# A change to a kernel

A Trainium2 kernel in raw Bass. Each change is traced through the code before it is run; then its result is given, and at the end why.

## The inputs

From the reference program:

~~~python
kernel_name = 'mk_conv_preact_d2_conv_nchw256_718ce3'
~~~

The reference program's inputs, by name, type and shape:

~~~text
x: float32 [4, 256, 64, 64]
L0_conv_w_off: float32 [27, 256, 3, 3]
L0_conv_b_off: float32 [27]
L0_conv_w_conv: float32 [256, 256, 3, 3]
L1_conv_w1: float32 [256, 256, 3, 3]
L1_conv_gamma1: float32 [256]
L1_conv_beta1: float32 [256]
L1_conv_w2: float32 [256, 256, 3, 3]
L1_conv_gamma2: float32 [256]
L1_conv_beta2: float32 [256]
~~~

## The kernel

This version passes the check below. Parts that the changes do not touch are left out, as marked.

~~~python
def build(nc, x, w_off, b_off, w_conv, w1, w2, bn_params, ident, group_avg, sel_hl, base, out):
    import concourse.bass as bass
    from concourse import mybir
    from contextlib import ExitStack
    F32, F32R, BF16, I32 = mybir.dt.float32, mybir.dt.float32r, mybir.dt.bfloat16, mybir.dt.int32
    ALU, ACT, AX = mybir.AluOpType, mybir.ActivationFunctionType, mybir.AxisListType
    ds = bass.ds
    NB, C, H, W = 4, 256, 64, 64
    CT = C // 128
    TAPS = 9
    RC = 8
    PX = RC * W
    NR = H // RC
# ... lines 14 to 20 stand in the diff
    tbl = [nc.dram_tensor(f"quads{b}", (QP, QP, 4, C), F32).ap() for b in range(NB)]
    x1_d = nc.dram_tensor("x1", (NB, C, H, W), F32).ap()
    h1_d = nc.dram_tensor("h1", (NB, C, H, W), F32).ap()
    def rows_of(t, b, r0, n):
        v = t.rearrange("b (t c) h w -> b c t h w", c=128)
        return v[ds(b, 1), :, :, ds(r0, n), :].rearrange("b c t h w -> (b c) t (h w)")
    def flat(ap):
        return ap.rearrange("p t h w -> p t (h w)")
    outer = ExitStack()
    names = ExitStack()
    def sem(n):
        return names.enter_context(nc.semaphore(n))
    def need(eng, s, v):
        if not isinstance(v, int) or v > 0:
            eng.wait_ge(s, v)
    s_held = sem("held")
    def hold(eng, s, v):
        if isinstance(v, int) and v <= 0:
            return
        eng.wait_ge(s, v)
        eng.sem_inc(s_held, 1)
    def sb(stack, n, shape, dt=F32):
        return stack.enter_context(nc.sbuf_tensor(n, shape, dt))
# ... lines 44 to 50 stand in the diff
        class Chunk:
            def __init__(self, b, r, r_half, p, first, last):
                self.b, self.r, self.p, self.first, self.last = b, r, p, first, last
                self.n, self.half = b * NR + r, b * (NR // 2) + r_half
# ... lines 55 to 60 stand in the diff
                emit(2 * j + 1, j, 1, False, False)
                emit(2 * j + 2, j + 1, 0, False, False)
            emit(NR - 1, NR // 2 - 1, 1, False, True)
        one = ExitStack()
        with one:
            G = sb(one, "G", [128, RING, 4 * C])
# ... lines 67 to 73 stand in the diff
            pf = sb(one, "pf", [128, 2, 2, CT, 10, W + 2], F32R)
            yT = sb(one, "yT", [128, PT, C])
            om_c = sb(one, "om_c", [64, PX])
            om = sb(one, "om", [128, PT, 27])
# ... lines 78 to 80 left out
            mk = sb(one, "mk", [128, 3, PT * TAPS])
# ... lines 82 to 85 left out
            xres = sb(one, "xres", [128, 2, CT, PX])
            x1c = sb(one, "x1c", [128, CT, PX])
            h1c = sb(one, "h1c", [128, CT, PX])
            idn = sb(one, "idn", [128, 128])
            gavg = sb(one, "gavg", [128, 128])
# ... lines 91 to 103 stand in the diff
            wmm = sb(one, "wmm", [2, 4])
            wall = sb(one, "wall", [128, 8])
            psA = ps(one, "psA", [128, 512])
            psX = ps(one, "psX", [128, 512])
# ... lines 108 to 124 stand in the diff
            s_gnst, s_gnmm, s_gnv, s_gnsq, s_gnok = sem("gn_moments"), sem("gn_group_sums"), sem("gn_var"), sem("gn_sqrt"), sem("gn_ready")
            s_gch, s_gsum = sem("gn_step"), sem("gn_aggregated")
            CREDIT = 2
            o_load = [sem(f"o_x_loaded{i}") for i in range(2)]
            o_y, o_hi, o_split, o_conv = sem("o_y_ready"), sem("o_hi_ready"), sem("o_split_ready"), sem("o_conv_done")
            o_tr, o_yt, o_tw = sem("o_y_transposed"), sem("o_yT_ready"), sem("o_table_written")
            o_omc, o_om, o_sig, o_ix, o_idx = sem("o_om_evacuated"), sem("o_om_turned"), sem("o_om_ready"), sem("o_index_step"), sem("o_index_ready")
            d_pick, d_qpick = sem("d_weights_picked"), sem("d_rows_picked")
            d_g = [sem(f"d_gathered{i}") for i in range(RING)]
            d_m0, d_mac, d_tr, d_st, d_conv = sem("d_first_corner"), sem("d_mac_done"), sem("d_transposed"), sem("d_st_ready"), sem("d_conv_done")
            d_xl = [sem(f"d_xres_loaded{i}") for i in range(2)]
            d_x1, d_stat, d_store = sem("d_x1_ready"), sem("d_stats_done"), sem("d_x1_stored")
# ... lines 137 to 157 stand in the diff
            def _(sp):
                for dst, src in ((idn[:], ident), (gavg[:], group_avg), (selhl[:], sel_hl),
                                 (base_s[:].rearrange("p r i -> p (r i)"), base.rearrange("p r i -> p (r i)")),
                                 (raw_off, w_off.rearrange("(t c) k j -> c t k j", c=128)),
                                 (gb[:], bn_params)):
# ... lines 163 to 218 stand in the diff
                            for dy in range(2):
                                for dx in range(2):
                                    dst = tbl[o.b][ds(o.r * RC + h + 1 - dy, PT, step=2), 1 - dx:1 - dx + W, 2 * dy + dx, :]
                                    sp.dma_start(dst.rearrange("t x c -> x t c"),
                                                 yT[64 * h:64 * h + 64, :, :]).then_inc(o_tw, 16)
# ... lines 224 to 230 left out
            def _(pool):
                pool.memset(ones[:], 1.0).then_inc(s_zero, 1)
                pool.memset(boff[:], 0.0).then_inc(s_zero, 1)
                pool.memset(xf[:], 0.0).then_inc(s_zero, 1)
# ... lines 235 to 244 stand in the diff
                    pool.tensor_copy(quad_c[:, d.p, :], quad[:, ds(d.r, 1), :].rearrange("p r i -> p (r i)")).then_inc(d_qpick, 1)
                    hold(pool, d_qpick, d.n + 1)
                    for i in range(NG):
                        if i % PT == RING % PT:
                            hold(pool, d_tr, TAPS * d.n + (i - RING) // PT + 1 + CREDIT)
                        pool.indirect_dma_start(
                            out=G[:, i % RING, :], out_offset=None, in_=tbl[d.b].rearrange("y x q c -> (y x) (q c)"),
                            in_offset=bass.IndirectOffsetOnAxis(ap=quad_c[:, d.p, i:i + 1], axis=0)).then_inc(d_g[i % RING], 16)
                schedule(pool, emit)
            @block.scalar
# ... lines 255 to 315 stand in the diff
                    act.activation(ST[:, k % 3], psT[:], ACT.Copy).then_inc(d_st, 1)
                for free in (f_h, d_m0):
                    act.sem_inc(free, CREDIT)
                schedule(act, emit)
            @block.vector
            def _(dve):
                count = [0]
                def step(ins):
# ... lines 324 to 329 stand in the diff
                step(dve.tensor_copy(woff[:, :, :, 0:27], raw_off))
# ... lines 331 to 337 stand in the diff
                    step(dve.tensor_reduce(wst[:, 2:3], raw, AX.X, ALU.min))
                    dve.tensor_scalar(wst[:, 2:3], wst[:, 2:3], -1.0, None, ALU.mult).then_inc(s_wtr, 1)
                    dve.wait_ge(s_wrd, 2 * m + 1)
# ... lines 341 to 348 left out
                    step(dve.tensor_scalar(wall[:, 4:5], wall[:, 4:5], 1.0 / 3.0, None, ALU.mult))
                    step(dve.tensor_tensor(wall[:, 5:6], wall[:, 2:3], wall[:, 4:5], ALU.add))
# ... lines 351 to 389 stand in the diff
                    rows = slice(c.top, c.top + c.rows)
                    for t in range(CT):
# ... lines 392 to 402 left out
                def finish_deform(b, r, n, p, half):
                    dve.wait_ge(d_conv, TAPS * (n + 1))
                    dve.wait_ge(d_xl[p], 16 * (half + 1))
                    need(dve, d_store, 16 * n)
                    dve.tensor_tensor(x1c[:], psD[:], xres[:, p], ALU.add).then_inc(d_x1, 1)
                    need(dve, d_x1, n + 1 + CREDIT)
# ... lines 409 to 421 stand in the diff
                        ins.then_inc(o_ix, 1)
                        c0[0] = c0[0] + 1
# ... lines 424 to 442 left out
                    for q in range(4):
                        ins = dve.tensor_tensor(kt(w4[:, q, :]), kt(mk[:, 1 + q // 2, :]), yx((P, Lf)[q % 2], 1), ALU.mult)
                    go(ins)
                    go(dve.scalar_tensor_tensor(kt(mk[:, 1, :]), yx(Fl, 0), float(QP), yx(Fl, 1), ALU.mult, ALU.add))
# ... lines 447 to 453 stand in the diff
                        dve.tensor_copy(wts_c[:, d.p, :], wts[:, ds(d.r, 1), :].rearrange("p r i -> p (r i)")).then_inc(d_pick, 1)
                        dve.wait_ge(d_pick, d.n + 1)
                    for k in range(TAPS):
                        if d:
                            for q in range(1, 4):
                                for t in range(PT):
# ... lines 460 to 514 stand in the diff
                        for t in range(CT):
                            for part in range(2):
                                ins = pe.matmul(acc[:, oc, :].rearrange("p (h w) -> p h w", h=RC), w[:, t, tap, oc * m:(oc + 1) * m],
                                                pad[:, c.p, part, t, dy:dy + RC, dx:dx + W],
                                                start=(first and t == 0 and part == 0), stop=(last and t == CT - 1 and part == 1))
                    return ins
                def deform_tap(d, k):
# ... lines 522 to 524 left out
                    for oc in range(CT):
                        for t in range(CT):
# ... lines 527 to 536 stand in the diff
                            for t in range(PT):
                                for c in range(CT):
                                    ins = pe.transpose(psT[:, c, t * 128:(t + 1) * 128],
                                                       G[:, (PT * k + t) % RING, c * 128:(c + 1) * 128], idn[:])
                            ins.then_inc(d_tr, 1)
                            if k > 0:
                                deform_tap(d, k - 1)
# ... lines 544 to 576 stand in the diff
        two = ExitStack()
        names2 = ExitStack()
        with two, names2:
# ... lines 580 to 586 stand in the diff
            XN = 2 * CT * 10 * W
            xg = flat_work[:, 0:XN].rearrange("p (q t h w) -> p q t h w", q=2, t=CT, h=10)
            bn2_stats = sb(two, "bn2_stats", [128, CT, NCH, 6])
            mv2 = sb(two, "mv2", [128, CT, 2])
            sq = sb(two, "sq", [128, CT])
# ... lines 592 to 598 stand in the diff
            e_lh = [sem2(f"e_h1_loaded{i}") for i in range(4)]
            e_st = [sem2(f"e_out_stored{i}") for i in range(4)]
            e_r1, e_mac, e_r2, e_sum = (sem2(n) for n in ("e_relu1", "e_mixed", "e_relu2", "e_out_ready"))
# ... lines 602 to 608 left out
                def emit(c):
                    hold(sp, g_split, c.n - 1 + CR)
                    sp.dma_start(flat(xg[:, c.p, :, c.top:c.top + c.rows, :]), rows_of(h1_d, c.b, c.y0, c.rows)).then_inc(g_load[c.p], 16)
# ... lines 612 to 626 left out
                def emit(c):
                    hold(pool, g_hi, c.n + 1)
                    rows = slice(c.top, c.top + c.rows)
                    if c.first or c.last:
                        edge = 0 if c.first else 9
                        for t in range(CT):
                            pool.memset(pg[:, c.p, 1, t, edge, 1:W + 1].bitcast(F32), 0.0)
                            pool.memset(pg[:, c.p, 0, t, edge, 1:W + 1].bitcast(F32), 0.0)
                    for t in range(CT):
                        i = pool.tensor_tensor(pg[:, c.p, 1, t, rows, 1:W + 1], xg[:, c.p, t, rows, :],
                                               pg[:, c.p, 0, t, rows, 1:W + 1].bitcast(F32), ALU.subtract)
                    i.then_inc(g_split, 1)
# ... lines 639 to 653 left out
                def emit(c):
                    act.wait_ge(g_load[c.p], 16 * (c.half + 1))
                    act.wait_ge(g_conv, c.n - 1 + CR)
                    rows = slice(c.top, c.top + c.rows)
                    for t in range(CT):
                        act.activation(pg[:, c.p, 0, t, rows, 1:W + 1], xg[:, c.p, t, rows, :], ACT.Relu,
                                       bias=bias_b[:, 0, t:t + 1], scale=scale_b[:, 0, t:t + 1])
                    for t in range(CT):
                        i = act.activation(xg[:, c.p, t, rows, :], xg[:, c.p, t, rows, :], ACT.Relu,
                                           bias=bias_b[:, 0, t:t + 1], scale=scale_b[:, 0, t:t + 1])
                    i.then_inc(g_hi, 1)
# ... lines 665 to 687 left out
            def _(dve):
                def batch_norm(m, stats):
# ... lines 690 to 696 left out
                    dve.wait_ge(g_bch, 4 * m + 2)
                    dve.tensor_tensor(scale_b[:, m, :], sq[:], gb[:, 2 * m, :], ALU.mult).then_inc(g_bch, 1)
                    dve.wait_ge(g_bch, 4 * m + 3)
                    dve.tensor_tensor(bias_b[:, m, :], mv2[:, :, 0], scale_b[:, m, :], ALU.mult).then_inc(g_bch, 1)
# ... lines 701 to 707 stand in the diff
                    dve.tensor_copy(dst, psG[:, c.p]).then_inc(g_h, 1)
                    for t in range(CT):
                        i = dve.bn_stats(bn2_stats[:, t, ds(c.n, 1), :].rearrange("p r s -> p (r s)"), psG[:, c.p, t, :])
                    i.then_inc(g_stat, 1)
# ... lines 712 to 717 left out
                with dve.Fori(0, NCH // 4) as j:
# ... lines 719 to 730 left out
                        mix(u)
                        add_x1(u - 1)
# ... lines 733 to 739 stand in the diff
                    for tap in range(TAPS):
                        dy, dx = tap // 3, tap % 3
# ... lines 742 to 748 stand in the diff
                    i.then_inc(g_conv, 1)
                pe.sem_inc(g_conv, CR)
# ... lines 751 to 770 left out
    ins = {"x": np.asarray(x), "w_off": by_input(L0_conv_w_off), "b_off": np.asarray(L0_conv_b_off),
           "w_conv": by_input(L0_conv_w_conv), "w1": by_input(L1_conv_w1), "w2": by_input(L1_conv_w2),
           "bn_params": params, "ident": eye, "group_avg": group, "sel_hl": sel, "base": grid}
# ... lines 774 to 779 left out
~~~

## The check

Each version is built for the chip and then run in the instruction-level simulator with its race detector on. The run must end, and the outputs must be finite and agree with the reference within bounds. A version can fail by a data race, a semaphore race, a deadlock, NaN or inf, wrong values, a read of memory that it has not written, or a refusal by the build. The simulator fills memory that was never written with NaN and refuses most reads of bytes that still belong to an earlier tile. The race detector takes semaphore waits and drains, with what follows from them, as order. Queue order serves between TensorE's matmuls and transposes, except in the row-tile case below; on another engine it does not order a compute instruction's write after an earlier compute instruction's read, whatever the distance. It also counts as data races, when nothing orders them, two engines on one PSUM bank and 32-partition quadrant, reads included; two matmuls from different row tiles of one tiling mode into one bank and quadrant; and two Pool instructions in which different Q7 cores both read or both write the same 16 partitions, the cores being counted from each operand's start partition. A wait on an engine's compute instruction covers its earlier compute instructions. Most reads of SBUF or PSUM bytes last written under another tensor's name are refused, padding included.

## Change 1, to the kernel above

~~~diff
--- before.py
+++ after.py
@@ -14,7 +14,7 @@
     NCH = NB * NR
     PT = PX // 128
     NG = TAPS * PT
-    RING = 9
+    RING = 12
     QP = 65
     NW = CT * TAPS * C
     EPS = 1e-5
@@ -44,7 +44,7 @@
     def ps(stack, n, shape, dt=F32):
         return stack.enter_context(nc.psum_tensor(n, shape, dt))
     with outer, names:
-        q2b = sb(outer, "q2b", [128, CT, TAPS, C], BF16)
+        qw = sb(outer, "qw", [128, CT, TAPS, C], F32R)
         bn1_stats = sb(outer, "bn1_stats", [128, CT, NCH, 6])
         gb = sb(outer, "gb", [128, 4, CT])
         eps_t = sb(outer, "eps_t", [128, 1])
@@ -55,6 +55,8 @@
                 self.top = 1 if first else 0
                 self.rows = 10 - (1 if first else 0) - (1 if last else 0)
                 self.y0 = r * RC - (0 if first else 1)
+            def before(self):
+                return Chunk(self.b, self.r - 1, self.half - self.b * (NR // 2) - (1 - self.p), 1 - self.p, False, False)
         def walk(eng, emit):
             emit(0, 0, 0, True, False)
             with eng.Fori(0, NR // 2 - 1) as j:
@@ -67,7 +69,6 @@
             ST = sb(one, "ST", [128, 3, CT, PX])
             wconv = sb(one, "wconv", [128, CT, TAPS, C])
             woff = sb(one, "woff", [128, CT, TAPS, 64], F32R)
-            q1 = sb(one, "q1", [128, CT, TAPS, C], F32R)
             xo = sb(one, "xo", [128, 2, CT, 10, W])
             xf = sb(one, "xf", [128, 2, CT, 10, W])
             po = sb(one, "po", [128, 2, 2, CT, 10, W + 2], F32R)
@@ -91,13 +92,14 @@
             selhl = sb(one, "selhl", [64, 27])
             boff = sb(one, "boff", [64, 1])
             ones = sb(one, "ones", [128, 128])
-            st0 = sb(one, "st0", [128, NB, CT, NR, 6])
+            xz = sb(one, "xz", [128, 2, CT, PX])
+            st0 = sb(one, "st0", [128, CT, NR, 6])
             st1 = sb(one, "st1", [128, CT, NR, 6])
-            mv = sb(one, "mv", [128, NB * CT, 2])
-            gm = sb(one, "gm", [128, NB * CT, 2])
-            gsq = sb(one, "gsq", [128, NB * CT])
-            sc0 = sb(one, "sc0", [128, NB, CT])
-            bi0 = sb(one, "bi0", [128, NB, CT])
+            mv = sb(one, "mv", [128, CT, 2])
+            gm = sb(one, "gm", [128, CT, 2])
+            gsq = sb(one, "gsq", [128, CT])
+            sc0 = sb(one, "sc0", [128, CT])
+            bi0 = sb(one, "bi0", [128, CT])
             sc1 = sb(one, "sc1", [128, CT])
             bi1 = sb(one, "bi1", [128, CT])
             wst = sb(one, "wst", [128, 4])
@@ -108,17 +110,17 @@
             psT = ps(one, "psT", [128, CT, PX])
             psD = ps(one, "psD", [128, CT, PX])
             psF = ps(one, "psF", [128, CT, PX])
-            ps_yT, ps_om, ps_gn, ps_w = psX[:, 0:C], psX[:, 256:256 + PT * 27], psX[:, 384:400], psX[:, 404:412]
+            ps_yT, ps_om, ps_gn = psX[:, 0:C], psX[:, 256:256 + PT * 27], psX[:, 384:384 + 2 * CT]
+            ps_w_row, ps_w = psD[0:2, 0, 0:128], psD[:, 1, 0:8]
             stage = G[:, 0:5, :].rearrange("p s c -> p (s c)")[:, 0:NW]
-            stage_g = G[:, 5:9, :].rearrange("p s c -> p (s c)")
+            tmpq = G[:, 5:10, :].rearrange("p s c -> p (s c)")[:, 0:NW]
             raw_off = ST[:, 0, :, :].rearrange("p t x -> p (t x)")[:, 0:CT * TAPS * 27].rearrange(
                 "p (t k j) -> p t k j", t=CT, k=TAPS)
-            tmpq = wconv[:, :, :, :].rearrange("p t k o -> p (t k o)")
             zero_sb = xf[:, 0, :, :, :].rearrange("p t h w -> p (t h w)")[:, 0:2 * C]
             s_const, s_zero, s_edge, s_wraw = sem("const_loaded"), sem("zeros_set"), sem("edges_written"), sem("wraw_loaded")
             s_wconv = sem("wconv_loaded")
-            s_sx = [sem(f"stat_x_loaded{i}") for i in range(2)]
-            s_sxd = sem("stat_x_done")
+            z_load = [sem(f"z_x_loaded{i}") for i in range(2)]
+            z_stat = sem("z_stats_done")
             s_init = sem("init_steps")
             s_tern, s_wtr, s_wrd, s_wbc = sem("ternary_done"), sem("w_transposed"), sem("w_reduced"), sem("w_broadcast")
             s_woff = sem("woff_split")
@@ -137,21 +139,14 @@
             f_load = [sem(f"f_x1_loaded{i}") for i in range(2)]
             f_y, f_hi, f_split, f_conv = sem("f_y_ready"), sem("f_hi_ready"), sem("f_split_ready"), sem("f_conv_done")
             f_h, f_stat, f_store = sem("f_h1_ready"), sem("f_stats_done"), sem("f_h1_stored")
-            def schedule(eng, emit, tail=None):
-                def slot(s, do_o, do_d, do_f):
+            def schedule(eng, emit):
+                for s in range(-2, NB + 1):
                     def at(r, rh, p, first, last):
-                        c = lambda b: Chunk(b, r, rh, p, first, last)
-                        emit(s, c(s + 1) if do_o else None, c(s) if do_d else None, c(s - 1) if do_f else None)
+                        emit(s, *(Chunk(b, r, rh, p, first, last) if 0 <= b < NB else None for b in (s + 2, s + 1, s, s - 1)))
                     walk(eng, at)
-                slot(-1, True, False, False)
-                slot(0, True, True, False)
-                for s in range(1, NB - 1):
-                    slot(s, True, True, True)
-                slot(NB - 1, False, True, True)
-                slot(NB, False, False, True)
-            NSX = NB * NR
-            O_TAPS = {2: [0, 1], 3: [2, 3], 4: [4, 5], 5: [6, 7], 6: [8]}
-            F_TAPS = {4: [0, 1], 5: [2, 3], 6: [4, 5], 7: [6, 7], 8: [8]}
+            O_TAPS = {1: [0, 1], 2: [2, 3], 3: [4], 4: [5, 6], 5: [7], 6: [8]}
+            F_TAPS = {2: [0], 3: [1, 2], 4: [3], 5: [4, 5], 6: [6], 7: [7, 8]}
+            NORMS = [(0, 0), (0, 1), (0, 2), (1, 0), (0, 3), (1, 1), (1, 2), (1, 3)]
             IXS = 13
             block = one.enter_context(nc.Block())
             @block.sync
@@ -163,56 +158,57 @@
                     sp.dma_start(dst, src).then_inc(s_const, 16)
                 sp.wait_ge(s_zero, 2)
                 sp.dma_start(boff[0:27, :], b_off.rearrange("(a o) -> a o", o=1)).then_inc(s_const, 16)
-                xs = x.rearrange("b (t c) (r h) w -> b r c t (h w)", c=128, h=RC)
-                for i in range(2):
-                    sp.dma_start(stage_g[:, i * 1024:(i + 1) * 1024].rearrange("p (t x) -> p t x", t=CT),
-                                 xs[0, i]).then_inc(s_sx[i], 16)
-                sp.dma_start(stage, w1.rearrange("(t c) k o -> c t (k o)", c=128)).then_inc(s_wraw, 16)
-                for n in range(2, NSX):
-                    sp.wait_ge(s_sxd, n - 1)
-                    sp.dma_start(stage_g[:, (n % 2) * 1024:(n % 2 + 1) * 1024].rearrange("p (t x) -> p t x", t=CT),
-                                 xs[n // NR, n % NR]).then_inc(s_sx[n % 2], 16)
-                edges = 0
-                sp.wait_ge(s_zero, 6)
-                for dsts in ([tbl[b][y, :, 2 * q:2 * q + 2, :].rearrange("x q c -> x (q c)")
-                              for b in range(NB) for y, q in ((0, 0), (QP - 1, 1))],
-                             [tbl[b][:, xx, q, :] for b in range(NB) for xx, q in ((0, 0), (0, 2), (QP - 1, 1), (QP - 1, 3))]):
-                    need(sp, s_edge, 16 * edges)
-                    for d in dsts:
+                sp.sem_inc(f_store, CREDIT)
+                sp.wait_ge(z_stat, CREDIT)
+                def load_z(z):
+                    hold(sp, z_stat, z.n - 1 + CREDIT)
+                    sp.dma_start(xz[:, z.p], rows_of(x, z.b, z.r * RC, RC)).then_inc(z_load[z.p], 16)
+                def one_time_loads():
+                    sp.dma_start(stage, w1.rearrange("(t c) k o -> c t (k o)", c=128)).then_inc(s_wraw, 16)
+                    sp.dma_start(wconv[:].rearrange("p t k o -> p t (k o)"),
+                                 w_conv.rearrange("(t c) k o -> c t (k o)", c=128)).then_inc(s_wconv, 16)
+                    table_border()
+                def table_border():
+                    sp.wait_ge(s_zero, 6)
+                    rows = [tbl[b][y, :, 2 * q:2 * q + 2, :].rearrange("x q c -> x (q c)") for b in range(NB) for y, q in ((0, 0), (QP - 1, 1))]
+                    cols = [tbl[b][:, xx, q, :] for b in range(NB) for xx, q in ((0, 0), (0, 2), (QP - 1, 1), (QP - 1, 3))]
+                    for d in rows:
                         sp.dma_start(d, zero_sb[0:QP, 0:d.shape[1]]).then_inc(s_edge, 16)
-                        edges += 1
-                sp.wait_ge(s_edge, 16 * edges)
-                sp.wait_ge(s_tern, 1)
-                sp.dma_start(stage, w2.rearrange("(t c) k o -> c t (k o)", c=128)).then_inc(s_wraw, 16)
-                sp.wait_ge(s_tern, 2)
-                sp.dma_start(wconv[:].rearrange("p t k o -> p t (k o)"),
-                             w_conv.rearrange("(t c) k o -> c t (k o)", c=128)).then_inc(s_wconv, 16)
-                sp.sem_inc(f_store, CREDIT)
+                    sp.wait_ge(s_edge, 16 * len(rows))
+                    for d in cols:
+                        sp.dma_start(d, zero_sb[0:QP, 0:d.shape[1]]).then_inc(s_edge, 16)
                 def store_x1(b, r, n):
                     hold(sp, d_x1, n + 1 + CREDIT)
                     sp.dma_start(rows_of(x1_d, b, r * RC, RC), x1c[:]).then_inc(d_store, 16)
-                def emit(s, o, d, f):
-                    if d:
-                        hold(sp, d_x1, d.n - 1 + CREDIT)
-                        sp.dma_start(xres[:, d.p], rows_of(x, d.b, d.r * RC, RC)).then_inc(d_xl[d.p], 16)
+                def load_f(f):
+                    hold(sp, f_split, f.n - 1 + CREDIT)
+                    sp.dma_start(flat(xf[:, f.p, :, f.top:f.top + f.rows, :]),
+                                 rows_of(x1_d, f.b, f.y0, f.rows)).then_inc(f_load[f.p], 16)
+                def emit(s, z, o, d, f):
                     if o:
+                        if s == -1 and o.first:
+                            one_time_loads()
                         hold(sp, o_split, o.n - 1 + CREDIT)
                         hold(sp, o_tr, PT * (o.n - 1) + CREDIT)
                         sp.dma_start(flat(xo[:, o.p, :, o.top:o.top + o.rows, :]),
                                      rows_of(x, o.b, o.y0, o.rows)).then_inc(o_load[o.p], 16)
-                    if d and not (isinstance(d.n, int) and d.n == 0):
-                        if d.first:
-                            store_x1(d.b - 1, NR - 1, d.n - 1)
-                        else:
-                            store_x1(d.b, d.r - 1, d.n - 1)
-                    if f:
-                        if f.first and isinstance(s, int) and s == NB:
-                            store_x1(NB - 1, NR - 1, NCH - 1)
-                        if f.first:
-                            hold(sp, d_store, 16 * (f.n + NR))
-                        hold(sp, f_split, f.n - 1 + CREDIT)
-                        sp.dma_start(flat(xf[:, f.p, :, f.top:f.top + f.rows, :]),
-                                     rows_of(x1_d, f.b, f.y0, f.rows)).then_inc(f_load[f.p], 16)
+                    if f and not f.first:
+                        load_f(f)
+                    if d:
+                        hold(sp, d_x1, d.n - 1 + CREDIT)
+                        sp.dma_start(xres[:, d.p], rows_of(x, d.b, d.r * RC, RC)).then_inc(d_xl[d.p], 16)
+                    if z:
+                        load_z(z)
+                    if d and not d.first:
+                        store_x1(d.b, d.r - 1, d.n - 1)
+                    if f and f.first:
+                        if s == 1:
+                            sp.wait_ge(s_edge, 16 * 6 * NB)
+                        store_x1(s - 1, NR - 1, f.n + NR - 1)
+                        hold(sp, d_store, 16 * (f.n + NR))
+                        load_f(f)
+                        if s == NB:
+                            sp.dma_start(stage, w2.rearrange("(t c) k o -> c t (k o)", c=128)).then_inc(s_wraw, 16)
                     if o:
                         hold(sp, o_yt, PT * (o.n + 1))
                         for h in range(2):
@@ -235,10 +231,13 @@
                 pool.memset(po[:].bitcast(F32), 0.0).then_inc(s_zero, 1)
                 pool.memset(pf[:].bitcast(F32), 0.0).then_inc(s_zero, 1)
                 pool.memset(eps_t[:], EPS).then_inc(s_zero, 1)
-                def emit(s, o, d, f):
+                def emit(s, z, o, d, f):
                     if not d:
                         return
                     if d.first:
+                        if s == 0:
+                            pool.wait_ge(s_tern, 1)
+                            pool.wait_ge(s_edge, 16 * 6 * NB)
                         hold(pool, o_tw, 128 * (d.n + NR))
                     hold(pool, o_idx, d.n + 1)
                     hold(pool, d_tr, TAPS * (d.n - 1) + CREDIT)
@@ -255,61 +254,70 @@
             def _(act):
                 act.wait_ge(s_zero, 6)
                 act.wait_ge(s_woff, 1)
-                act.wait_ge(s_gnv, 1)
-                act.activation(gsq[:], gsq[:], ACT.Sqrt, bias=eps_t[:, 0:1]).then_inc(s_gnsq, 1)
-                act.wait_ge(s_gnok, 1)
                 act.wait_ge(s_const, 112)
-                act.wait_ge(s_edge, 384)
-                def emit(s, o, d, f):
+                def group_sqrt(norm):
+                    act.wait_ge(s_gnv, NORMS.index(norm) + 1)
+                    act.activation(gsq[:], gsq[:], ACT.Sqrt, bias=eps_t[:, 0:1]).then_inc(s_gnsq, 1)
+                def om_evac(o):
+                    act.wait_ge(o_conv, o.n + 1 + CREDIT)
+                    act.activation(om_c[:], psA[0:64, :], ACT.Identity, bias=boff[:, 0:1], scale=1.0).then_inc(o_omc, 1)
+                def om_turned(o):
+                    act.wait_ge(o_om, o.n + 1)
+                    need(act, o_idx, o.n)
+                    act.activation(om[:].rearrange("p t j -> p (t j)"), ps_om, ACT.Copy).then_inc(o_sig, 1)
+                    act.activation(mk[:, 0, :].rearrange("p (t k) -> p t k", t=PT),
+                                   ps_om.rearrange("p (t j) -> p t j", t=PT)[:, :, 18:27], ACT.Sigmoid).then_inc(o_sig, 1)
+                def emit(s, z, o, d, f):
                     for k in range(TAPS):
                         if f and f.first and k == 1:
-                            act.wait_ge(s_gnv, f.b + 2)
-                            act.activation(gsq[:, 0:CT], gsq[:, 0:CT], ACT.Sqrt, bias=eps_t[:, 0:1]).then_inc(s_gnsq, 1)
+                            group_sqrt((1, f.b))
                         if d:
                             if k == 0:
                                 act.wait_ge(d_pick, d.n + 1)
                             for t in range(PT):
                                 i = PT * k + t
-                                act.wait_ge(d_g[i % RING], 16 * (4 * d.n + i // RING + 1))
+                                act.wait_ge(d_g[i % RING], 16 * (NG // RING * d.n + i // RING + 1))
                                 g = G[:, i % RING, 0:C]
                                 act.activation(g, g, ACT.Copy, scale=wts_c[:, d.p, i:i + 1]).then_inc(d_m0, 1)
                             if k > 0:
                                 st_evac(d, k - 1)
-                        if o and k == 1:
+                        if o and k == 0:
                             hold(act, o_load[o.p], 16 * (o.half + 1))
+                            if o.first:
+                                act.wait_ge(s_gnok, NORMS.index((0, o.b)) + 1)
                             for t in range(CT):
                                 v = xo[:, o.p, t, o.top:o.top + o.rows, :]
-                                i = act.activation(v, v, ACT.Identity, bias=bi0[:, ds(o.b, 1), t], scale=sc0[:, ds(o.b, 1), t])
+                                i = act.activation(v, v, ACT.Identity, bias=bi0[:, t:t + 1], scale=sc0[:, t:t + 1])
                             i.then_inc(o_y, 1)
-                        if o and 4 <= k < 4 + PT:
-                            need(act, o_tr, PT * o.n + k - 3 + CREDIT)
-                            if k == 4:
+                            if not o.first:
+                                om_evac(o.before())
+                        if o and k == 2 and not o.first:
+                            om_turned(o.before())
+                        if o and 3 <= k < 3 + PT:
+                            act.wait_ge(o_tr, PT * o.n + k - 2 + CREDIT)
+                            if k == 3:
                                 need(act, o_tw, 128 * o.n)
-                            act.activation(yT[:, k - 4, :], ps_yT, ACT.Copy).then_inc(o_yt, 1)
-                        if f and k == 3:
+                            act.activation(yT[:, k - 3, :], ps_yT, ACT.Copy).then_inc(o_yt, 1)
+                        if f and k == 1:
                             if f.first:
-                                act.wait_ge(s_gnok, f.b + 2)
-                            act.wait_ge(f_load[f.p], 16 * (f.half + 1))
+                                act.wait_ge(s_gnok, NORMS.index((1, f.b)) + 1)
+                            hold(act, f_load[f.p], 16 * (f.half + 1))
                             for t in range(CT):
                                 v = xf[:, f.p, t, f.top:f.top + f.rows, :]
                                 i = act.activation(v, v, ACT.Identity, bias=bi1[:, t:t + 1], scale=sc1[:, t:t + 1])
                             i.then_inc(f_y, 1)
-                    if o:
-                        need(act, o_conv, o.n + 1 + CREDIT)
-                        act.activation(om_c[:], psA[0:64, :], ACT.Identity, bias=boff[:, 0:1], scale=1.0).then_inc(o_omc, 1)
+                        if f and k == 8:
+                            act.wait_ge(f_conv, f.n + 1 + CREDIT)
+                            act.wait_ge(f_store, 16 * f.n + CREDIT)
+                            act.wait_ge(f_stat, f.n + CREDIT)
+                            act.activation(h1c[:], psF[:], ACT.Copy).then_inc(f_h, 1)
                     if d:
                         st_evac(d, TAPS - 1)
-                    if f:
-                        act.wait_ge(f_conv, f.n + 1 + CREDIT)
-                        act.wait_ge(f_store, 16 * f.n + CREDIT)
-                        act.wait_ge(f_stat, f.n + CREDIT)
-                        act.activation(h1c[:], psF[:], ACT.Copy).then_inc(f_h, 1)
-                    if o:
-                        act.wait_ge(o_om, o.n + 1)
-                        need(act, o_idx, o.n)
-                        act.activation(om[:].rearrange("p t j -> p (t j)"), ps_om, ACT.Copy).then_inc(o_sig, 1)
-                        act.activation(mk[:, 0, :].rearrange("p (t k) -> p t k", t=PT),
-                                       ps_om.rearrange("p (t j) -> p t j", t=PT)[:, :, 18:27], ACT.Sigmoid).then_inc(o_sig, 1)
+                    if o and o.last:
+                        om_evac(o)
+                        om_turned(o)
+                    if z and z.last:
+                        group_sqrt((0, z.b))
                 def st_evac(d, k):
                     need(act, d_tr, TAPS * d.n + k + 1 + CREDIT)
                     need(act, d_conv, TAPS * d.n + k - 2)
@@ -324,6 +332,8 @@
                     ins.then_inc(s_init, 1)
                     count[0] += 1
                     dve.wait_ge(s_init, count[0])
+                for free in (f_split, o_split, d_x1, d_mac, z_stat, f_stat):
+                    dve.sem_inc(free, CREDIT)
                 dve.wait_ge(s_const, 112)
                 dve.wait_ge(s_zero, 6)
                 step(dve.memset(woff[:].bitcast(F32), 0.0))
@@ -331,7 +341,7 @@
                 for t in range(CT):
                     i = dve.tensor_tensor(woff[:, t, :, 32:59], raw_off[:, t], woff[:, t, :, 0:27].bitcast(F32), ALU.subtract)
                 i.then_inc(s_woff, 1)
-                def ternary(m, raw, q):
+                def ternary(m, raw):
                     dve.wait_ge(s_wraw, 16 * (m + 1))
                     dve.tensor_reduce(wst[:, 0:1], raw, AX.X, ALU.add)
                     dve.tensor_reduce(wst[:, 1:2], raw, AX.X, ALU.max)
@@ -351,39 +361,31 @@
                     step(dve.tensor_tensor(wall[:, 6:7], wall[:, 1:2], wall[:, 4:5], ALU.subtract))
                     step(dve.tensor_scalar(tmpq, raw, wall[:, 3:4], wall[:, 6:7], ALU.subtract, ALU.is_gt))
                     step(dve.tensor_scalar(raw, raw, wall[:, 3:4], wall[:, 5:6], ALU.subtract, ALU.is_lt))
-                    dve.tensor_tensor(q, tmpq, raw, ALU.subtract).then_inc(s_tern, 1)
-                ps_w_row = psX[0:2, 0:128]
-                ternary(0, stage, q1[:].rearrange("p t k o -> p (t k o)"))
-                for n in range(NSX):
-                    dve.wait_ge(s_sx[n % 2], 16 * (n // 2 + 1))
-                    for t in range(CT):
-                        i = dve.bn_stats(st0[:, n // NR, t, n % NR, :],
-                                         stage_g[:, (n % 2) * 1024 + t * 512:(n % 2) * 1024 + (t + 1) * 512])
-                    i.then_inc(s_sxd, 1)
-                dve.wait_ge(s_sxd, NSX)
-                for i in range(NB * CT):
-                    ins = dve.bn_aggr(mv[:, i, :], st0[:, i // CT, i % CT].rearrange("p r s -> p (r s)"))
-                step(ins)
+                def ternary_out():
+                    dve.tensor_tensor(qw[:].rearrange("p t k o -> p (t k o)"), tmpq, stage, ALU.subtract).then_inc(s_tern, 1)
                 GS = 5
-                def group_norm(c, k, scale, bias):
-                    mean, var = mv[:, 0:k, 0], mv[:, 0:k, 1]
-                    dve.tensor_tensor(gsq[:, 0:k], mean, mean, ALU.mult).then_inc(s_gch, 1)
+                def group_norm(norm, stats, scale, bias):
+                    c = NORMS.index(norm)
+                    for t in range(CT):
+                        ins = dve.bn_aggr(mv[:, t, :], stats[:, t].rearrange("p r s -> p (r s)"))
+                    ins.then_inc(s_gsum, 1)
+                    dve.wait_ge(s_gsum, c + 1)
+                    mean, var = mv[:, :, 0], mv[:, :, 1]
+                    dve.tensor_tensor(gsq[:], mean, mean, ALU.mult).then_inc(s_gch, 1)
                     dve.wait_ge(s_gch, GS * c + 1)
-                    dve.tensor_tensor(var, var, gsq[:, 0:k], ALU.add).then_inc(s_gnst, 1)
+                    dve.tensor_tensor(var, var, gsq[:], ALU.add).then_inc(s_gnst, 1)
                     dve.wait_ge(s_gnmm, c + 1)
-                    dve.tensor_copy(gm[:, 0:k, :].rearrange("p k m -> p (k m)"), ps_gn[:, 0:2 * k]).then_inc(s_gch, 1)
+                    dve.tensor_copy(gm[:].rearrange("p k m -> p (k m)"), ps_gn).then_inc(s_gch, 1)
                     dve.wait_ge(s_gch, GS * c + 2)
-                    dve.tensor_tensor(gsq[:, 0:k], gm[:, 0:k, 0], gm[:, 0:k, 0], ALU.mult).then_inc(s_gch, 1)
+                    dve.tensor_tensor(gsq[:], gm[:, :, 0], gm[:, :, 0], ALU.mult).then_inc(s_gch, 1)
                     dve.wait_ge(s_gch, GS * c + 3)
-                    dve.tensor_tensor(gsq[:, 0:k], gm[:, 0:k, 1], gsq[:, 0:k], ALU.subtract).then_inc(s_gch, 1)
+                    dve.tensor_tensor(gsq[:], gm[:, :, 1], gsq[:], ALU.subtract).then_inc(s_gch, 1)
                     dve.wait_ge(s_gch, GS * c + 4)
-                    dve.tensor_scalar(gsq[:, 0:k], gsq[:, 0:k], 0.0, None, ALU.max).then_inc(s_gnv, 1)
+                    dve.tensor_scalar(gsq[:], gsq[:], 0.0, None, ALU.max).then_inc(s_gnv, 1)
                     dve.wait_ge(s_gnsq, c + 1)
-                    dve.reciprocal(scale, gsq[:, 0:k]).then_inc(s_gch, 1)
+                    dve.reciprocal(scale, gsq[:]).then_inc(s_gch, 1)
                     dve.wait_ge(s_gch, GS * c + 5)
-                    dve.scalar_tensor_tensor(bias, gm[:, 0:k, 0], -1.0, scale, ALU.mult, ALU.mult).then_inc(s_gnok, 1)
-                group_norm(0, NB * CT, sc0[:].rearrange("p b t -> p (b t)"), bi0[:].rearrange("p b t -> p (b t)"))
-                ternary(1, stage, q2b[:].rearrange("p t k o -> p (t k o)"))
+                    dve.scalar_tensor_tensor(bias, gm[:, :, 0], -1.0, scale, ALU.mult, ALU.mult).then_inc(s_gnok, 1)
                 def split(c, src, pad, y, hi, done, conv):
                     dve.wait_ge(y, c.n + 1)
                     dve.wait_ge(conv, c.n - 1 + CREDIT)
@@ -409,13 +411,11 @@
                     for t in range(CT):
                         i = dve.bn_stats(st1[:, t, ds(r, 1), :].rearrange("p r s -> p (r s)"), x1c[:, t, :])
                     i.then_inc(d_stat, 1)
-                def gn1(b):
-                    hold(dve, d_stat, NR * (b + 1))
-                    for t in range(CT):
-                        ins = dve.bn_aggr(mv[:, t, :], st1[:, t].rearrange("p r s -> p (r s)"))
-                    ins.then_inc(s_gsum, 1)
-                    dve.wait_ge(s_gsum, b + 1)
-                    group_norm(b + 1, CT, sc1[:], bi1[:])
+                def take_stats(z):
+                    dve.wait_ge(z_load[z.p], 16 * (z.half + 1))
+                    for t in range(CT):
+                        i = dve.bn_stats(st0[:, t, ds(z.r, 1), :].rearrange("p r s -> p (r s)"), xz[:, z.p, t, :])
+                    i.then_inc(z_stat, 1)
                 def indices(o):
                     c0 = [IXS * o.n]
                     def go(ins):
@@ -447,7 +447,7 @@
                     if not (isinstance(o.b, int) and o.b == 0):
                         dve.wait_ge(d_qpick, o.n - NR + 1)
                     dve.tensor_copy(quad[:, ds(o.r, 1), :].rearrange("p r i -> p (r i)"), mk[:, 1, :]).then_inc(o_idx, 1)
-                def emit(s, o, d, f):
+                def emit(s, z, o, d, f):
                     if d:
                         need(dve, d_mac, 3 * NG * (d.n - 1) + CREDIT)
                         need(dve, d_m0, NG * (d.n - 1) + CREDIT)
@@ -460,55 +460,56 @@
                                     i = PT * k + t
                                     g = G[:, i % RING, :]
                                     if q == 1:
-                                        need(dve, d_m0, NG * d.n + i + 1 + CREDIT)
+                                        dve.wait_ge(d_m0, NG * d.n + i + 1 + CREDIT)
                                     else:
-                                        need(dve, d_mac, 3 * NG * d.n + 3 * PT * k + PT * (q - 2) + t + 1 + CREDIT)
+                                        dve.wait_ge(d_mac, 3 * NG * d.n + 3 * PT * k + PT * (q - 2) + t + 1 + CREDIT)
                                     dve.scalar_tensor_tensor(g[:, 0:C], g[:, q * C:(q + 1) * C], wts_c[:, d.p, q * NG + i:q * NG + i + 1],
                                                              g[:, 0:C], ALU.mult, ALU.add).then_inc(d_mac, 1)
-                            if k == 0:
-                                if d.first:
-                                    if not isinstance(d.b, int) or d.b > 0:
-                                        finish_deform(d.b - 1, NR - 1, d.n - 1, 1, d.half - 1)
-                                        gn1(d.b - 1)
-                                else:
-                                    finish_deform(d.b, d.r - 1, d.n - 1, 1 - d.p, d.half if d.p else d.half - 1)
-                        elif k == 0 and f and f.first and isinstance(s, int) and s == NB:
-                            finish_deform(NB - 1, NR - 1, NCH - 1, 1, NCH // 2 - 1)
-                            gn1(NB - 1)
-                        if o and k == 1:
+                            if k == 0 and not d.first:
+                                finish_deform(d.b, d.r - 1, d.n - 1, 1 - d.p, d.half if d.p else d.half - 1)
+                        if k == 0 and f and f.first:
+                            finish_deform(s - 1, NR - 1, f.n + NR - 1, 1, f.half + NR // 2 - 1)
+                            dve.wait_ge(d_stat, NR * s)
+                            group_norm((1, s - 1), st1, sc1[:], bi1[:])
+                        if o and k == 0:
                             split(o, xo, po, o_y, o_hi, o_split, o_conv)
-                        if f and k == 3:
+                        if f and k == 1:
                             split(f, xf, pf, f_y, f_hi, f_split, f_conv)
+                        if o and k == 2 and not o.first:
+                            indices(o.before())
+                        if z and k == 4:
+                            take_stats(z)
                     if f:
                         dve.wait_ge(f_h, f.n + 1 + CREDIT)
                         for t in range(CT):
                             ins = dve.bn_stats(bn1_stats[:, t, ds(f.n, 1), :].rearrange("p r s -> p (r s)"), h1c[:, t, :])
                         ins.then_inc(f_stat, 1)
-                    if o:
+                    if s == -1 and o.first:
+                        ternary(0, stage)
+                        ternary_out()
+                    if s == NB and f.first:
+                        ternary(1, stage)
+                    if o and o.last:
                         indices(o)
-                for free in (f_split, o_split, d_x1, d_mac):
-                    dve.sem_inc(free, CREDIT)
-                dve.sem_inc(f_stat, CREDIT)
+                    if z and z.last:
+                        dve.wait_ge(z_stat, NR * (s + 3) + CREDIT)
+                        group_norm((0, z.b), st0, sc0[:], bi0[:])
                 schedule(dve, emit)
+                dve.wait_ge(f_conv, NCH + CREDIT)
+                ternary_out()
             @block.tensor
             def _(pe):
                 pe.wait_ge(s_zero, 6)
                 pe.wait_ge(s_const, 112)
                 def weight_extremes(m):
                     pe.wait_ge(s_wtr, 2 * m + 1)
-                    pe.transpose(psX[0:2, 0:128], wst[:, 1:3], idn[:]).then_inc(s_wrd, 1)
+                    pe.transpose(ps_w_row, wst[:, 1:3], idn[:]).then_inc(s_wrd, 1)
                     pe.wait_ge(s_wtr, 2 * m + 2)
                     pe.matmul(ps_w[:, 0:1], ones[:], wst[:, 0:1], start=True, stop=True)
                     pe.matmul(ps_w[:, 1:3], ones[0:2, :], wmm[:, 1:3], start=True, stop=True).then_inc(s_wrd, 1)
-                def group_sums(c, k):
-                    pe.wait_ge(s_gnst, c + 1)
-                    pe.matmul(ps_gn[:, 0:2 * k], gavg[:], mv[:, 0:k, :].rearrange("p k m -> p (k m)"), start=True, stop=True).then_inc(s_gnmm, 1)
-                weight_extremes(0)
-                group_sums(0, NB * CT)
-                weight_extremes(1)
-                pe.wait_ge(s_woff, 1)
-                pe.wait_ge(s_tern, 2)
-                pe.wait_ge(s_wconv, 16)
+                def group_sums(norm):
+                    pe.wait_ge(s_gnst, NORMS.index(norm) + 1)
+                    pe.matmul(ps_gn, gavg[:], mv[:].rearrange("p k m -> p (k m)"), start=True, stop=True).then_inc(s_gnmm, 1)
                 def conv_tap(c, pad, w, acc, tap, first, last, m):
                     dy, dx = tap // 3, tap % 3
                     for oc in range(acc.shape[1]):
@@ -527,10 +528,20 @@
                             ins = pe.matmul(psD[:, oc, :], wconv[:, t, k, oc * 128:(oc + 1) * 128], ST[:, k % 3, t, :],
                                             start=(k == 0 and t == 0), stop=(k == TAPS - 1 and t == CT - 1))
                     ins.then_inc(d_conv, 1)
-                def emit(s, o, d, f):
+                def turn_om(o):
+                    pe.wait_ge(o_omc, o.n + 1)
+                    need(pe, o_sig, 2 * o.n)
+                    for t in range(PT):
+                        ins = pe.matmul(ps_om[:, t * 27:(t + 1) * 27], om_c[:, t * 128:(t + 1) * 128], selhl[:], start=True, stop=True)
+                    ins.then_inc(o_om, 1)
+                def emit(s, z, o, d, f):
+                    if s == -1 and o.first:
+                        pe.wait_ge(s_woff, 1)
+                    if s == 0 and d.first:
+                        pe.wait_ge(s_wconv, 16)
                     for k in range(TAPS):
                         if f and f.first and k == 1:
-                            group_sums(s, CT)
+                            group_sums((1, f.b))
                         if d:
                             need(pe, d_mac, 3 * NG * d.n + 3 * PT * (k + 1) + CREDIT)
                             need(pe, d_st, TAPS * d.n + k)
@@ -544,33 +555,39 @@
                         if o:
                             for tap in O_TAPS.get(k, []):
                                 if tap == 0:
-                                    need(pe, o_split, o.n + 1 + CREDIT)
+                                    pe.wait_ge(o_split, o.n + 1 + CREDIT)
                                     need(pe, o_omc, o.n)
                                 ins = conv_tap(o, po, woff, psA[0:64, :].rearrange("p (o x) -> p o x", o=1), tap, tap == 0, tap == TAPS - 1, 64)
                                 if tap == TAPS - 1:
                                     ins.then_inc(o_conv, 1)
-                            if 3 <= k < 3 + PT:
-                                need(pe, o_yt, PT * o.n + k - 3)
+                            if k == 1 and not o.first:
+                                turn_om(o.before())
+                            if 2 <= k < 2 + PT:
+                                need(pe, o_yt, PT * o.n + k - 2)
                                 for c in range(CT):
                                     ins = pe.transpose(ps_yT[:, c * 128:(c + 1) * 128],
-                                                       xo[:, o.p, c, 1 + 2 * (k - 3):3 + 2 * (k - 3), :].rearrange("p h w -> p (h w)"), idn[:])
+                                                       xo[:, o.p, c, 1 + 2 * (k - 2):3 + 2 * (k - 2), :].rearrange("p h w -> p (h w)"), idn[:])
                                 ins.then_inc(o_tr, 1)
                         if f:
                             for tap in F_TAPS.get(k, []):
                                 if tap == 0:
+                                    if s == 1 and f.first:
+                                        pe.wait_ge(s_tern, 1)
                                     pe.wait_ge(f_split, f.n + 1 + CREDIT)
                                     pe.wait_ge(f_h, f.n + CREDIT)
-                                ins = conv_tap(f, pf, q1, psF, tap, tap == 0, tap == TAPS - 1, 128)
+                                ins = conv_tap(f, pf, qw, psF, tap, tap == 0, tap == TAPS - 1, 128)
                                 if tap == TAPS - 1:
                                     ins.then_inc(f_conv, 1)
                     if d:
                         deform_tap(d, TAPS - 1)
-                    if o:
-                        pe.wait_ge(o_omc, o.n + 1)
-                        need(pe, o_sig, 2 * o.n)
-                        for t in range(PT):
-                            ins = pe.matmul(ps_om[:, t * 27:(t + 1) * 27], om_c[:, t * 128:(t + 1) * 128], selhl[:], start=True, stop=True)
-                        ins.then_inc(o_om, 1)
+                    if s == -1 and o.first:
+                        weight_extremes(0)
+                    if s == NB and f.first:
+                        weight_extremes(1)
+                    if o and o.last:
+                        turn_om(o)
+                    if z and z.last:
+                        group_sums((0, z.b))
                 for free in (f_conv, o_conv, o_tr, d_tr):
                     pe.sem_inc(free, CREDIT)
                 schedule(pe, emit)
@@ -580,7 +597,6 @@
             def sem2(n):
                 return names2.enter_context(nc.semaphore(n))
             h2 = sb(two, "h2", [128, CT, NCH * PX])
-            q2 = sb(two, "q2", [128, CT, TAPS, C], F32R)
             work = sb(two, "work", [128, 6, CT * PX])
             pg = sb(two, "pg", [128, 2, 2, CT, 10, W + 2], F32R)
             flat_work = work[:].rearrange("p s x -> p (s x)")
@@ -592,7 +608,7 @@
             scale_b = sb(two, "scale_b", [128, 2, CT])
             bias_b = sb(two, "bias_b", [128, 2, CT])
             psG = ps(two, "psG", [128, 2, CT, PX])
-            g_q, g_zero, g_ag, g_sq, g_bn, g_bch = (sem2(n) for n in ("q2_ready", "borders_zero", "bn_moments", "bn_sqrt", "bn_ready", "bn_step"))
+            g_zero, g_ag, g_sq, g_bn, g_bch = (sem2(n) for n in ("borders_zero", "bn_moments", "bn_sqrt", "bn_ready", "bn_step"))
             g_load = [sem2(f"g_h1_loaded{i}") for i in range(2)]
             g_y, g_hi, g_split, g_conv, g_h, g_stat = (sem2(n) for n in ("g_y", "g_hi", "g_split", "g_conv", "g_h2", "g_stats"))
             e_lx = [sem2(f"e_x1_loaded{i}") for i in range(2)]
@@ -701,7 +717,6 @@
                     dve.wait_ge(g_bch, 4 * m + 4)
                     dve.tensor_tensor(bias_b[:, m, :], gb[:, 2 * m + 1, :], bias_b[:, m, :], ALU.subtract).then_inc(g_bn, 1)
                 batch_norm(0, bn1_stats)
-                dve.tensor_copy(q2[:].rearrange("p t k o -> p (t k o)"), q2b[:].rearrange("p t k o -> p (t k o)")).then_inc(g_q, 1)
                 def emit(c):
                     dve.wait_ge(g_conv, c.n + 1 + CR)
                     dst = h2[:, :, ds(c.n * PX, PX)]
@@ -733,7 +748,6 @@
                     add_x1(3)
             @block2.tensor
             def _(pe):
-                pe.wait_ge(g_q, 1)
                 def emit(c):
                     pe.wait_ge(g_split, c.n + 1 + CR)
                     pe.wait_ge(g_stat, c.n - 1 + CR)
@@ -742,7 +756,7 @@
                         for oc in range(CT):
                             for t in range(CT):
                                 for part in range(2):
-                                    i = pe.matmul(psG[:, c.p, oc, :].rearrange("p (h w) -> p h w", h=RC), q2[:, t, tap, oc * 128:(oc + 1) * 128],
+                                    i = pe.matmul(psG[:, c.p, oc, :].rearrange("p (h w) -> p h w", h=RC), qw[:, t, tap, oc * 128:(oc + 1) * 128],
                                                   pg[:, c.p, part, t, dy:dy + RC, dx:dx + W],
                                                   start=(tap == 0 and t == 0 and part == 0),
                                                   stop=(tap == TAPS - 1 and t == CT - 1 and part == 1))
~~~

### Trace

1. The diff, in order.
 - RING 9→12, so G becomes [128, 12, 1024].
 - `q2b` (BF16) and `q1` become one `qw` F32R in `outer`.
 - `Chunk.before()` is new.
 - `xz` is added; st0, mv, gm, gsq, sc0 and bi0 shrink to one image.
 - `ps_w_row` and `ps_w` move from psX to psD; ps_yT, ps_om and ps_gn stay in psX; `tmpq` moves to G[:, 5:10].
 - `schedule` becomes four stages z, o, d, f, with new tap tables and NORMS.
 - SP: z loads, one-time loads, border writes and reordered stores.
 - Pool: waits on s_tern and s_edge at s == 0.
 - ACT: `om_evac` and `om_turned` of the previous chunk move into k == 0 and k == 2 of the next; the yT copies move to k = 3..6.
 - DVE: `take_stats`, per-image `group_norm`, split ternary, `indices(o.before())` at k == 2.
 - PE: `turn_om(o.before())` at k == 1, transposes at k = 2..5, group sums in two places.
 - Phase two: `q2` and `g_q` removed, `qw` used.

2. Ring. Does RING = 12 free slots in time? `if i % PT == RING % PT` is now i % 4 == 0, and the hold is 9n + (i-12)//4 + 1 + 2. For n = 0: i = 0 gives 0 (skipped), i = 12 gives 3, meaning tap 0 transposed, which used slots 0..3. For n = 1, i = 0: 9, meaning 7 transposes, i.e. taps 0..6; tap 6 used slots 0..3. i = 32 at n = 0 gives 8, taps 0..5; tap 5 used slots 8..11. The ACT wait `16 * (NG // RING * d.n + i // RING + 1)` counts 3 per chunk. Correct.

3. Weights in G. Stage is slots 0-4 and tmpq slots 5-9 (5120 words for 4608). Do gathers overwrite them? Pool waits `s_tern, 1` at s == 0, signalled by `ternary_out`, which reads both. At s == NB the w2 load follows a hold on d_store for the last x1 chunk, which follows DVE's wait on d_conv and so PE's transposes. `ternary_out` the second time waits `f_conv, NCH + CREDIT`, so PE has finished with `qw`. Phase two's PE waits g_split, downstream of DVE's later batch norm through ACT (its wait on g_bn is in left-out lines). Closed.

4. Borders. Rows 8 plus columns 16 make 24, and 16*6*4 = 384. The zeros come from xf, and SP waits for 384 at s == 1 before loading xf. Pool waits the same before gathering. Closed.

5. Space. Phase one grows by 12288 (G) + 9216 (qw over q2b) - 18432 (q1) + 8192 (xz) - about 1300 (statistics). The printed tensors come to about 201,600 bytes: qw 18432, G 49152, ST 12288, wconv 18432, woff 4608, xo and xf 20480, po and pf 42240, yT 4096, om_c 2048, xres 8192, x1c and h1c 8192, xz 8192 and the small ones. The limit is about 208 KiB. The left-out index and weight tables decide the remaining 11 KB; their shapes are not printed. PSUM is psA 1, psX 1, psT 2, psD 2, psF 2 = 8 banks, unchanged.

6. psD as scratch. `weight_extremes(0)` runs at s == -1, before any deform tap; `weight_extremes(1)` at s == NB waits s_wtr, which DVE raises after `finish_deform` read psD. Closed.

7. ps_gn in psX. For norm (0, b), DVE runs `indices(o)` before `group_norm` at the last chunk, and PE's group sums wait s_gnst. The next transposes into psX follow `o_split`, which DVE raises after the norm, since split of the next chunk comes later on its queue. For norm (1, b), DVE's k == 0 runs the norm before `split(o, ...)`, and PE's k = 1 tap 0 waits o_split before the k = 2 transposes. Closed.

8. ps_om against ps_yT, both in bank psX. Take s = -1, chunk o with n = 1, previous chunk 0. PE at k == 1: taps 0 and 1 wait `o_split, o.n + 1 + CREDIT` = 4 and `o_omc` 1, then `turn_om(o.before())` writes ps_om and raises o_om to 1. PE at k == 2: taps 2 and 3, then `need(pe, o_yt, PT * o.n + k - 2)` = 4, then transposes into ps_yT. ACT at k == 2: `om_turned` waits o_om ≥ 1 and reads ps_om twice (Copy and Sigmoid). Does anything hold PE's k == 2 transposes until those reads are done?

9. Candidates. o_yt = 4 is reached by chunk 0's copies in the previous emit, before `om_turned(0)` in ACT's queue, so it says nothing. o_split for chunk 1 is raised by DVE at k == 0, while DVE's `indices(o.before())`, the consumer of the om results, comes at k == 2. `o_omc` precedes the reads. `need(pe, o_sig, 2 * o.n)` in turn_om counts the chunk before that one (0 here). At s = -1 there is no d and no f, so no other wait lies between. Nothing closes it.

10. Middle trip, with d and f present, s = 2. PE at k = 2 waits d_mac for tap 2 and d_st for 9n + 2. These rest on ACT's m0 scaling and `st_evac(d, 1)`, both issued before `om_turned` in the same k. The transposes still run free of the ACT reads. The o_yt wait at k = 3 (PT*n + 1) does lie after om_turned in ACT's queue, so only the k = 2 transposes are exposed. In the earlier layout the turn stood at the end of the emit and DVE's indices preceded the next split, which ordered it.

11. The columns differ (0..255 against 256..363), but the Trainium skill's PSUM page makes the conflict a matter of bank and 32-partition quadrant, not address: a TensorE write beside a ScalarE read there raises PSUM_COLLISION. Both accesses cover all 128 partitions.

12. Deadlock, briefly. `before()` gives half j for both parities; ACT's k == 0 evacuation needs o_conv from PE's k = 6 of the previous emit; DVE's norm (1) needs PE's k == 1, reached with only k = 0 MACs; ACT's k == 0 needs nothing later. No cycle appears.

13. Forecast: the unordered pair in psX exists in every non-first o chunk and first shows in slot -1, before outputs can matter. Tight SBUF is the lesser alternative; a data race on the PSUM bank is expected.

Verdict before the run: it fails with a data race (chance of passing: 7 in 100).

### Result

The version failed with a data race.

~~~text
PsumBankConflict: PSUM bank conflict (core 0): Activation READ(psX) and the earlier PE WRITE(psX) both use PSUM bank 1, partitions 0-31, and nothing orders them: the earlier instruction is PE instruction #70 and engine Activation is only synchronized with PE instructions through #60.
Prior Instruction I-14346 :  PE Matmult out=[dt.float32@psX_set+128:[[512, 128], [1, 128]]] in=[dt.float32@idn_set:[[128, 128], [1, 128]], dt.float32@xo_set+1984:[[2560, 128], [1, 128]]] start_tensor_calc=True stop_tensor_calc=True is_transpose=True tile_size=(128, 128) tile_position=(0, 0)  update:S[o_y_transposed]++1
Current Instruction I-3924 : ACT Activation wait:S[o_index_ready]>=R[Activation_tmp_3914] out=[dt.float32@om_set:[[108, 128], [1, 108]]] in=[dt.float32@psX_set+256:[[512, 128], [1, 108]], 0, 1, 0] func=ActivationFunctionType.Copy  update:S[o_om_ready]++1
~~~

## Trying a fix

Step 9 found it: `xo_set+1984` is p = 1, c = 1, row 1, and `psX_set+128` the second half of `ps_yT`, so the k == 2 transpose. The Activation at `psX_set+256` is `om_turned`. PE must wait for `o_sig` at 2 * o.n.

~~~diff
--- before.py
+++ after.py
@@ -563,4 +563,6 @@
                             if k == 1 and not o.first:
                                 turn_om(o.before())
+                            if k == 2:
+                                need(pe, o_sig, 2 * o.n)
                             if 2 <= k < 2 + PT:
                                 need(pe, o_yt, PT * o.n + k - 2)
~~~

Each `om_turned` raises `o_sig` twice, so 2 * o.n covers both reads of chunk n - 1. ACT reaches them with what PE has done through k == 1, and `o_idx` comes from the DVE's preceding indices, so no cycle appears. The next increments need PE's later `turn_om`, so the count cannot race. The k = 3..5 transposes already follow through `o_yt`. What remains is a second fault that the first one hid, in the long reordering or in left-out lines. Chance of passing: 81 in 100.

The patched version passed the check.

The run bears out that ordering the k == 2 transposes after both `om_turned` reads removes the conflict, and no second fault showed; the patched version was not run on a chip. The patch cures the fault and keeps the whole change. It gives up only the overlap of PE's k == 2 transposes, and what follows them in its queue, with ACT's two reads. The printed code shows no other place to mend.

## Why change 1 failed

The deciding rule, bank and quadrant regardless of column, is in the check and the Trainium skill's PSUM page. Before the change the om reads ended the chunk, so in ACT's queue they stood before the activations of the next chunk that raise `o_y`. DVE's `split` waits for `o_y`, and PE awaited `o_split` at tap 0 before its first transpose. In the change ACT raises `o_y` at k == 0 and reads ps_om only at k == 2, so that chain no longer covers the reads. On a chip the read can return wrong data and the run can end with an error when the two accesses overlap.

The trace in hindsight. Steps 8, 9 and 11 decided it, and they hold. Step 5 left the SBUF total open because some table shapes are left out; the run reached the race, so the build accepted the space. Step 3 leaned on an unseen g_bn wait, and step 7 likely on `indices` waiting for o_sig in left-out lines. Step 10 named `indices` for the earlier order, but the printed wait of `split` on `o_y` is enough for it. Deadlock freedom in step 12 was not settled by the failing run, which stopped at the race; the patched version, with one more PE wait, ran to its end.

To carry over. When a PSUM read is moved into the next chunk's pipeline, check that each later TensorE write into any column of that bank, in the same quadrants, is ordered after the read, for example by a wait on the read's own count or on the count of a later compute instruction of the reading engine, because the wait that ordered them before may now be met before the read.
